# A change to a kernel

A Trainium2 kernel in Tile. Each change is traced through the code before it is run; then its result is given, and at the end why.

## The inputs

From the reference program:

~~~python
kernel_name = 'mk_conv_seq_d2_conv_nchw256_6d8f5b'
~~~

The reference program's inputs, by name, type and shape:

~~~text
x: float32 [4, 256, 64, 64]
L0_conv_wq: float32 [32, 256]
L0_conv_bq: float32 [32]
L0_conv_wk: float32 [32, 256]
L0_conv_bk: float32 [32]
L0_conv_wv: float32 [256, 256]
L0_conv_bv: float32 [256]
L0_conv_gamma: float32 [1]
L1_conv_gn1_w: float32 [256]
L1_conv_gn1_b: float32 [256]
L1_conv_f_w: float32 [96, 256]
L1_conv_f_b: float32 [96]
L1_conv_v_w: float32 [96, 256]
L1_conv_v_b: float32 [96]
L1_conv_proj_w: float32 [256, 96]
L1_conv_proj_b: float32 [256]
L1_conv_sim_alpha: float32 []
L1_conv_sim_beta: float32 []
L1_conv_ls1: float32 [256]
L1_conv_gn2_w: float32 [256]
L1_conv_gn2_b: float32 [256]
L1_conv_mlp_w1: float32 [1024, 256]
L1_conv_mlp_b1: float32 [1024]
L1_conv_mlp_w2: float32 [256, 1024]
L1_conv_mlp_b2: float32 [256]
L1_conv_ls2: float32 [256]
L1_conv_dw_w: float32 [256]
L1_conv_dw_g: float32 [256]
L1_conv_dw_b: float32 [256]
L1_conv_dw_m: float32 [256]
L1_conv_dw_v: float32 [256]
L1_conv_pw_w: float32 [256, 256]
L1_conv_pw_g: float32 [256]
L1_conv_pw_b: float32 [256]
L1_conv_pw_m: float32 [256]
L1_conv_pw_v: float32 [256]
~~~

## The kernel

This version passes the check below. Parts that the changes do not touch are left out, as marked.

~~~python
from contextlib import ExitStack
import concourse.bass as bass
import concourse.tile as tile
from concourse import mybir
from concourse.masks import make_identity
from concourse._compat import with_exitstack
F32 = mybir.dt.float32
AF = mybir.ActivationFunctionType
ALU = mybir.AluOpType
AX = mybir.AxisListType
P = 128
B, C, H, W = 4, 256, 64, 64
N = H * W
KC = C // P
NB = 512
NBLK = N // NB
XT = 1024
D = 32
HEADS, HD = 4, 24
ED = HEADS * HD
HID = 4 * C
GN_EPS = 1e-5
BN_EPS = 1e-3
L2_EPS = 1e-12
RG, GRP = 4, N // NB
LEAD, SLOTS = 10, 10
PC = [
# ... lines 28 to 30 left out
PV = {"b1": 0, "f_b": 8, "bq": 9, "bk": 10, "alpha": 11, "beta": 12, "gamma": 13}
NPV = 14
K_H4, K_H64, K_BD, K_POOL = 0, 4, 68, 164
NK = 676
@with_exitstack
def attention_then_cluster_block(
    ctx: ExitStack,
    tc: tile.TileContext,
    x: bass.AP,
    wqk: bass.AP,
    wv: bass.AP,
    wfv: bass.AP,
    wproj: bass.AP,
    w1: bass.AP,
    w2: bass.AP,
    wpw: bass.AP,
    pc: bass.AP,
# ... lines 48 to 52 left out
):
    nc = tc.nc
    PSUM = bass.MemoryType.PSUM
    const = ctx.enter_context(tc.tile_pool(name="const", bufs=1))
    big = ctx.enter_context(tc.tile_pool(name="big", bufs=1))
    spool = ctx.enter_context(tc.tile_pool(name="spool", bufs=N // XT + SLOTS))
    swap = ctx.enter_context(tc.tile_pool(name="swap", bufs=1))
    work = ctx.enter_context(tc.tile_pool(name="work", bufs=2))
    small = ctx.enter_context(tc.tile_pool(name="small", bufs=2))
    ps_s = ctx.enter_context(tc.tile_pool(name="ps_s", bufs=2, space=PSUM))
    ps_a = ctx.enter_context(tc.tile_pool(name="ps_a", bufs=1, space=PSUM))
    ps_m = ctx.enter_context(tc.tile_pool(name="ps_m", bufs=2, space=PSUM))
    dram = ctx.enter_context(tc.tile_pool(name="dram", bufs=2, space=bass.MemoryType.DRAM))
    def everywhere(dst, rows, name):
        d = dram.tile([NB], F32, tag="row", name=f"row_{name}")
        nc.sync.dma_start(out=d.rearrange("(a b) -> a b", b=D), in_=rows)
        nc.sync.dma_start(out=dst, in_=d.partition_broadcast(P))
    def load_x(b, t, dma=nc.sync):
        xb = x[b].rearrange("(k p) h w -> p k (h w)", p=P)
        xt = spool.tile([P, KC, XT], F32, tag="s", name=f"x_{b}_{t}")
        for k in range(KC):
            dma.dma_start(out=xt[:, k, :], in_=xb[:, k, t * XT : (t + 1) * XT])
        return xt
    def loaded(name, ap, shape):
        t = const.tile(shape, F32, name=name)
        nc.sync.dma_start(out=t, in_=ap)
        return t
    xs0 = [load_x(0, 0)]
    wqk_s = const.tile([P, KC, 2, D], F32, name="wqk_s")
    for k in range(KC):
        nc.scalar.dma_start(out=wqk_s[:, k], in_=wqk[k * P : (k + 1) * P, :, :D])
    bqk_s = const.tile([P, 2], F32, name="bqk_s")
    xs0.append(load_x(0, 1, nc.scalar))
    for r in range(RG):
        nc.scalar.dma_start(
            out=bqk_s[r * D : (r + 1) * D, :], in_=pv[:D, PV["bq"] : PV["bq"] + 2]
        )
    wv_s = loaded("wv_s", wv.rearrange("(k p) m -> p k m", p=P), [P, KC, C])
    gbv = const.tile([P, KC], F32, name="gbv")
    nc.sync.dma_start(out=gbv, in_=bv.rearrange("(k p) -> p k", p=P))
    xs0 += [load_x(0, t) for t in range(2, N // XT)]
    pv_s = loaded("pv_s", pv, [P, NPV])
    pc_s = loaded("pc_s", pc.rearrange("(k p) n -> p k n", p=P), [P, KC, len(PC)])
    h64 = loaded("h64", consts[:, K_H64:K_BD], [P, 64])
    pool_w = const.tile([P, 8, 32], F32, name="pool_w")
    nc.gpsimd.memset(pool_w, 0.0)
    nc.sync.dma_start(
        out=pool_w[:, :, :16], in_=consts[:, K_POOL : K_POOL + P].rearrange("p (j s) -> p j s", j=8)
    )
    own_w = {}
    def load_mix(b):
        own_w["mix"] = swap.tile([P, KC, 2, 2 * ED + 32], F32, tag="mix", name=f"mix_{b}")
        for f in range(2):
            nc.sync.dma_start(
                out=own_w["mix"][:, :, f, 16 : 16 + 2 * ED],
                in_=wfv.rearrange("(k p) m -> p k m", p=P),
            )
    load_mix("first")
    fvb = const.tile([P, 2 * ED], F32, name="fvb")
    nc.sync.dma_start(out=fvb[:, ED:], in_=v_b.partition_broadcast(P))
    wproj_s = const.tile([ED + 1, C], F32, name="wproj_s")
    nc.sync.dma_start(out=wproj_s[:ED], in_=wproj)
    ipb = PC.index("proj_b")
    nc.sync.dma_start(out=wproj_s[ED:, :], in_=pc[:, ipb : ipb + 1].rearrange("c o -> o c"))
    wpw_s = loaded("wpw_s", wpw.rearrange("(k p) m -> p k m", p=P), [P, KC, C])
    pw_q = [wpw_s[:, k, h * P : (h + 1) * P] for k in range(KC) for h in range(2)]
    nc.gpsimd.tensor_tensor(pw_q[1], pw_q[1], pw_q[3], ALU.add)
    nc.gpsimd.tensor_scalar(pw_q[3], pw_q[3], -1.0, None, ALU.mult)
    ident = const.tile([P, P], F32, name="ident")
    make_identity(nc, ident)
    ones = const.tile([P, P], F32, name="ones")
    nc.gpsimd.memset(ones, 1.0)
    avg = const.tile([P, P], F32, name="avg")
    nc.gpsimd.memset(avg, 1.0 / P)
    left = const.tile([P, P], F32, name="left")
    nc.vector.tensor_tensor(left, ident, avg, ALU.subtract)
    rank = const.tile([P, 4], F32, name="rank")
    for m in range(4):
        nc.gpsimd.memset(rank[:, m : m + 1], 4.0 - m)
    def par(name, k=None):
        i = PC.index(name)
        return pc_s[:, :, i] if k is None else pc_s[:, k, i : i + 1]
    def pvc(name, p=P, off=0):
        i = PV[name] + off
        return pv_s[:p, i : i + 1]
    def rsqrt(dst, src, eps, meanwhile=lambda: None):
        nc.vector.tensor_scalar(dst, src, eps, None, ALU.add)
        nc.scalar.activation(dst, dst, AF.Sqrt)
        meanwhile()
        nc.vector.reciprocal(dst, dst)
    dw_d = const.tile([P, KC], F32, name="dw_d")
    dw_e = const.tile([P, KC], F32, name="dw_e")
    pw_s = const.tile([P, KC], F32, name="pw_s")
    pw_e = const.tile([P, KC], F32, name="pw_e")
    lsb1 = const.tile([P, KC], F32, name="lsb1")
    ab = const.tile([P, 2], F32, name="ab")
    wf_t = const.tile([ED, C], F32, name="wf_t")
    fb_w = pv_s[:ED, PV["f_b"] : PV["f_b"] + 1].to_broadcast([ED, P])
    def load_mlp(b):
        w1_s = own_w["w1"] = swap.tile([P, KC, HID], F32, tag="w1", name=f"w1_{b}")
        w2_s = own_w["w2"] = swap.tile([P, HID // P, C], F32, tag="w2", name=f"w2_{b}")
        nc.sync.dma_start(out=w1_s, in_=w1.rearrange("(k p) m -> p k m", p=P))
        nc.sync.dma_start(out=w2_s, in_=w2.rearrange("(k p) m -> p k m", p=P))
        own_w["q"] = [
            w1_s[:, k, h * HID // 2 : (h + 1) * HID // 2] for k in range(KC) for h in range(2)
        ]
    def turn_mlp():
        _, w_cd, _, w_d = own_w["q"]
        nc.gpsimd.tensor_tensor(w_cd, w_cd, w_d, ALU.add)
        nc.gpsimd.tensor_scalar(w_d, w_d, -1.0, None, ALU.mult)
    def derived():
# ... lines 164 to 177 left out
        tps = ps_m.tile([P, NB], F32, tag="m", name="wf_p")
        for k in range(KC):
            nc.tensor.transpose(
                tps[:ED, k * P : (k + 1) * P], own_w["mix"][:, k, 0, 16 : 16 + ED], ident
            )
        nc.tensor.matmul(tps[:, C : C + ED], fb_w, ident[:ED, :ED], start=True, stop=True)
        nc.vector.tensor_copy(wf_t, tps[:ED, :C])
        nc.vector.tensor_copy(fvb[:, :ED], tps[:, C : C + ED])
    gab = const.tile([P, 2 * KC], F32, name="gab")
    probe = const.tile([P, 1], F32, name="probe")
    nc.gpsimd.memset(probe, 1.0)
    def table(f):
        nc.scalar.activation(probe, probe, f)
    def group_norm(b, which, stats, fill, between=lambda: None, meanwhile=lambda: None):
        nm = f"{which}_{b}"
        mv = small.tile([P, 2], F32, tag="mv", name=f"mv_{nm}")
        nc.vector.bn_aggr(mv, stats.rearrange("p i s -> p (i s)"))
        ps1 = ps_a.tile([P, NB], F32, tag="a0", name=f"gnm_{nm}")
        nc.tensor.matmul(ps1[:, 0:1], left, mv[:, 0:1], start=True, stop=True)
        nc.tensor.matmul(ps1[:, 1:2], avg, mv[:, 0:1], start=True, stop=True)
        fill(1)
        dv = small.tile([P, 2], F32, tag="dv", name=f"dv_{nm}")
# ... lines 200 to 205 left out
        ps2 = ps_a.tile([P, NB], F32, tag="a1", name=f"gnv_{nm}")
        nc.tensor.matmul(ps2[:, 0:1], avg, mv[:, 1:2], start=True, stop=True)
        rstd = small.tile([P, 1], F32, tag="rstd", name=f"rstd_{nm}")
        rsqrt(rstd, ps2[:, 0:1], GN_EPS, meanwhile)
        fill(3 if which == "gn1" else 2)
        ga = small.tile([P, KC], F32, tag="ga", name=f"ga_{nm}")
        gb = small.tile([P, KC], F32, tag="gb", name=f"gb_{nm}")
# ... lines 213 to 215 left out
    def block(tiles, k, nb):
        o = (nb % 2) * NB
        return tiles[nb // 2][:, k, o : o + NB]
    class Parts:
        pass
    def attention(b, xs):
        own = {}
        stats = small.tile([P, 2 * NBLK, 6], F32, tag="stats", name=f"st1_{b}")
        cells = small.tile([P, KC, NBLK, 4], F32, tag="cells", name=f"cells_{b}")
        qs, slots, mxs, accs, tops, rdens, ts = {}, {}, {}, {}, {}, {}, {}
        def k_half(i):
            if i == 0:
                own["k"] = big.tile([P, GRP, P], F32, tag="k", name=f"k_{b}")
            ps = ps_m.tile([P, 2, 2, P], F32, tag="m", name=f"kp_{b}_{i}")
            for t in range(2):
                for k in range(KC):
                    for r in range(RG):
                        nc.tensor.matmul(
                            ps[r * D : (r + 1) * D, t],
                            wqk_s[:, k, 1],
                            xs[2 * i + t][:, k].rearrange("p (g r n) -> p r g n", g=2, r=RG)[:, r],
                            start=(k == 0),
                            stop=(k == KC - 1),
                        )
            nc.scalar.activation(
                own["k"][:, 4 * i : 4 * i + 4, :].rearrange("p (t g) n -> p t g n", t=2),
                ps,
                AF.Identity,
# ... lines 244 to 246 left out
        def v_half(i):
            if i == 0:
                own["v"] = big.tile([P, N // P, C], F32, tag="v", name=f"v_{b}")
            if i % 2 == 0:
                vps[0] = ps_m.tile([P, 2, C], F32, tag="m", name=f"vp_{b}_{i // 2}")
# ... lines 252 to 260 left out
            if i % 2:
                nc.scalar.copy(own["v"][:, i - 1 : i + 1, :], vps[0])
        def v_pair(i):
            v_half(2 * i)
            v_half(2 * i + 1)
        def q_four(i):
            ps = ps_m.tile([P, NB], F32, tag="m", name=f"qp_{b}_{i}")
            for k in range(KC):
                for r in range(RG):
                    nc.tensor.matmul(
                        ps[r * D : (r + 1) * D],
                        wqk_s[:, k, 0],
                        block(xs, k, 4 * i + r),
                        start=(k == 0),
                        stop=(k == KC - 1),
                    )
            own["q"] = work.tile([P, NB], F32, tag="q4", bufs=1, name=f"q4_{b}_{i}")
            nc.scalar.activation(own["q"], ps, AF.Identity, bias=bqk_s[:, 0:1])
        def q_block(nb, dma=nc.scalar):
            qs[nb] = work.tile([P, NB], F32, tag="q", name=f"q_{b}_{nb}")
            r = nb % 4
            for g in range(RG):
                dma.dma_start(
                    out=qs[nb][g * D : (g + 1) * D], in_=own["q"][r * D : (r + 1) * D]
                )
        def score(u, hooks=None, later=None):
            nb, g = divmod(u, GRP)
            q_s, k_s = qs[nb], own["k"]
            pool, tag = (swap, "w1") if u % (SLOTS + 1) == SLOTS else (spool, "s")
            s = slots[u] = pool.tile([P, RG, NB], F32, tag=tag, name=f"s_{b}_{u}")
            halves = [
                ps_s.tile([P, 2, NB], F32, tag="s", name=f"sc_{b}_{u}_{h}") for h in range(2)
            ]
            for r in range(RG):
                rows = slice(r * D, (r + 1) * D)
                nc.tensor.matmul(
                    halves[r // 2][:, r % 2, :], k_s[rows, g, :], q_s[rows, :], start=True, stop=True
                )
            if g == 0:
                tops[nb] = work.tile([P, 2, NB], F32, tag="top", bufs=1, name=f"top_{b}_{nb}")
            top = tops[nb]
            if hooks is not None:
                nc.scalar.copy(s[:, 0:2, :], halves[0])
                hooks.append(lambda: nc.scalar.copy(s[:, 2:4, :], halves[1]))
                for h in range(1 if g == 0 else 0, 2):
                    for i in range(2):
                        later.append(
                            lambda h=h, i=i: nc.vector.tensor_tensor(
                                top[:, i], s[:, i] if g == 0 else top[:, i], s[:, 2 * h + i], ALU.max
                            )
                        )
                return
            nc.scalar.copy(s[:, 0:2, :], halves[0])
            if g == 0:
                nc.vector.tensor_tensor(top, halves[1], s[:, 0:2, :], ALU.max)
            else:
                nc.vector.tensor_tensor(top, halves[1], top, ALU.max)
            nc.scalar.copy(s[:, 2:4, :], halves[1])
            if g:
                nc.vector.tensor_tensor(top, halves[0], top, ALU.max)
        def fold(nb):
            top = tops[nb]
            nc.vector.tensor_tensor(top[:, 0], top[:, 0], top[:, 1], ALU.max)
        def across(nb, tag="w2"):
            top = tops.pop(nb)
            tp = ps_m.tile([P, 4, P], F32, tag="m", name=f"tt_{b}_{nb}")
            for j in range(4):
                nc.tensor.transpose(tp[:, j, :], top[:, 0, j * P : (j + 1) * P], ident)
            mx = small.tile([P, 4], F32, tag="mx", name=f"mx_{b}_{nb}")
            nc.vector.tensor_reduce(mx, tp, AX.X, ALU.max)
            dg = work.tile([P, 4, P], F32, tag=tag, bufs=1, name=f"dg_{b}_{nb}")
            nc.vector.tensor_tensor(
                dg,
                ident.unsqueeze(1).to_broadcast([P, 4, P]),
                mx.unsqueeze(2).to_broadcast([P, 4, P]),
                ALU.mult,
            )
            return dg
        def spare():
            if "w2" not in own:
                own["w2"] = swap.tile([P, 7, P], F32, tag="w2", name=f"few_{b}")
                nc.gpsimd.memset(own["w2"][:, :3], 0.0)
            return own["w2"]
        def reduced(src, flipped, low, op):
            nc.vector.transpose(flipped, src)
            nc.vector.tensor_reduce(
                low[:, :16], flipped.rearrange("p (c n) -> p c n", n=D), AX.X, op
            )
            four = low[:D, D : D + 64].rearrange("p (r c) -> p r c", r=4)
            for r in range(4):
                nc.vector.tensor_copy(four[:, r], low[r * D : (r + 1) * D, :16])
            one = low[:D, 3 * D : 4 * D]
            nc.vector.tensor_reduce(
                one[:, :16], low[:D, D : D + 64].rearrange("p (r c) -> p c r", r=4), AX.X, op
            )
            return one
        def rows(one, low, dst, name):
            nc.vector.transpose(low[:D, :D], one)
            everywhere(dst, low[:16, :D], name)
        def highest(nb):
            top = tops.pop(nb)
            low = spare()[:, nb % 2]
            one = reduced(top[:, 0], top[:, 1], low, ALU.max)
            mb = work.tile([P, NB], F32, tag="w2", bufs=1, name=f"mr_{b}_{nb}")
            rows(one, low, mb, f"mx_{b}_{nb}")
            return mb
        def known(nb, mb):
            mxs[nb] = ps_m.tile([P, NB], F32, tag="m", name=f"mb_{b}_{nb}")
            nc.scalar.copy(mxs[nb], mb)
        def spread(nb, dg):
            mxs[nb] = ps_m.tile([P, NB], F32, tag="m", name=f"mb_{b}_{nb}")
            nc.tensor.matmul(
                mxs[nb], ones, dg.rearrange("p j n -> p (j n)"), start=True, stop=True
            )
        def exps(u):
            nb, g = divmod(u, GRP)
            s = slots[u]
            if g == 0:
                accs[nb] = work.tile([P, 2, NB], F32, tag="acc", bufs=1, name=f"acc_{b}_{nb}")
            acc = accs[nb]
            for h in range(2):
                sh = s[:, 2 * h : 2 * h + 2, :]
                nc.vector.tensor_tensor(
                    sh, sh, mxs[nb].unsqueeze(1).to_broadcast([P, 2, NB]), ALU.subtract
                )
                nc.scalar.activation(sh, sh, AF.Exp)
            if g == 0:
                nc.gpsimd.tensor_tensor(acc, s[:, 0:2], s[:, 2:4], ALU.add)
            else:
                for h in range(2):
                    nc.gpsimd.tensor_tensor(acc, acc, s[:, 2 * h : 2 * h + 2], ALU.add)
        def weigh(u, av, quarter):
            g = u % GRP
            for c in range(KC):
                nc.tensor.matmul(
                    av[c],
                    own["v"][:, RG * g + quarter, c * P : (c + 1) * P],
                    slots[u][:, quarter, :],
                    start=(g == 0 and quarter == 0),
                    stop=(g == GRP - 1 and quarter == RG - 1),
                )
        def gather(nb):
            acc = accs.pop(nb)
            rdens[nb] = work.tile([P, NB], F32, tag="rden", bufs=1, name=f"rden_{b}_{nb}")
            nc.gpsimd.tensor_tensor(rdens[nb], acc[:, 0], acc[:, 1], ALU.add)
        def clear(nb, av):
            ts[nb] = work.tile([P, KC, NB], F32, tag="t", bufs=1, name=f"t_{b}_{nb}")
            nc.scalar.activation(ts[nb][:, 0], av[0], AF.Identity, scale=pvc("gamma"))
            nc.vector.tensor_scalar(ts[nb][:, 1], av[1], pvc("gamma"), None, ALU.mult)
        def total(nb):
            few = spare()
            low = few[:, 2]
            flipped = few[:, 3:].rearrange("p a n -> p (a n)")
            one = reduced(rdens[nb], flipped, low, ALU.add)
            nc.vector.reciprocal(one[:, :16], one[:, :16])
            rows(one, low, rdens[nb], f"rd_{b}_{nb}")
        def add(nb):
            t_s, rden = ts.pop(nb), rdens.pop(nb)
            nc.gpsimd.tensor_tensor(
                t_s, t_s, rden.unsqueeze(1).to_broadcast([P, KC, NB]), ALU.mult
            )
            o = (nb % 2) * NB
            yb = xs[nb // 2][:, :, o : o + NB]
            nc.gpsimd.tensor_tensor(yb, yb, t_s, ALU.add)
        def seen(nb):
            for c in range(KC):
                nc.vector.bn_stats(stats[:, 2 * nb + c, :], block(xs, c, nb))
        def pooled(nb):
            o = (nb % 2) * NB
            nc.vector.tensor_reduce(
                cells[:, :, nb, :],
                xs[nb // 2][:, :, o : o + NB].rearrange("p k (h a w) -> p k a h w", h=8, a=4),
                AX.XY,
                ALU.add,
            )
        units = NBLK * GRP
        half = {}
        def alone():
# ... lines 439 to 442 left out
            for i in range(4):
                v_pair(i)
            for u in range(GRP):
                if u == RG - 1:
                    k_half(1)
                hooks, maxima = [], []
                score(u, hooks, maxima)
                for f in hooks + maxima:
                    f()
                v_pair(u + 4)
            fold(0)
            for i in range(GRP + 4, GRP + 6):
                v_pair(i)
            half["dg"] = across(0)
            v_pair(GRP + 6)
            spread(0, half["dg"])
            v_pair(GRP + 7)
            exps(0)
            score(GRP)
        def maximum():
            half["dg"] = across(0, "t")
        def first():
            spread(0, half["dg"])
        at = {(u, 0): u + LEAD for u in range(units - LEAD)}
        if b:
            for i in range(6):
                del at[i, 0]
            at.update({divmod((14 * i + 10) // 5, RG): GRP + i for i in range(8)})
        else:
            for i in range(6):
                del at[i, 0]
            at.update({divmod(3 * i + 2, RG): GRP + 1 + i for i in range(7)})
        def due(u, quarter):
            p = at.get((u, quarter))
            if p is not None:
                score(p)
                if p % GRP == GRP - 1:
                    fold(p // GRP)
        def weighting(ahead, fill, early):
            mb, av = None, None
            biased = {u: (i // KC, i % KC) for i, u in enumerate((3, 4, 5, 6, 20, 28, 36, 44))}
            for u in range(units):
                nb, g = divmod(u, GRP)
                more = nb + 1 < NBLK
                if g == 0:
                    av = [
                        ps_a.tile([P, NB], F32, tag=f"a{c}", name=f"av{c}_{b}_{nb}")
                        for c in range(KC)
                    ]
                if g + 1 < GRP:
                    exps(u + 1)
                else:
                    gather(nb)
                p = u + LEAD
                if u == units - 4:
                    load_mix(b)
# ... lines 499 to 502 left out
                if p - units > 1:
                    ahead()
                if g == GRP - 1 and more:
                    exps(u + 1)
                weigh(u, av, 0)
                due(u, 1)
                weigh(u, av, 1)
                if nb:
                    if g == 0:
                        total(nb - 1)
                    elif g == 3:
                        add(nb - 1)
                    elif g == 5:
                        seen(nb - 1)
                    elif g == 7:
                        pooled(nb - 1)
                due(u, 2)
                weigh(u, av, 2)
                if g == GRP - 2 and more:
                    known(nb + 1, mb)
                due(u, 3)
                if g == GRP - 3 and more:
                    mb = highest(nb + 1)
                weigh(u, av, 3)
                if u == 1:
                    early()
                if u in biased:
                    t, c = biased[u]
                    nc.scalar.activation(
                        xs[t][:, c], xs[t][:, c], AF.Identity, bias=gbv[:, c : c + 1]
                    )
                if u == 2 * GRP + 1:
                    q_four(1)
                if g == 3 and nb + 2 < NBLK:
                    q_block(nb + 2)
                if g == GRP - 1 and more:
                    clear(nb, av)
            nb = NBLK - 1
            table(AF.Sqrt)
            den = ps_m.tile([P, NB], F32, tag="m", name=f"den_{b}_{nb}")
            for j in range(4):
                nc.tensor.matmul(
                    den[j * D : (j + 1) * D, :P],
                    ones[:, :D],
                    rdens[nb][:, j * P : (j + 1) * P],
                    start=True,
                    stop=True,
                )
            fill(2)
            t_s = work.tile([P, KC, NB], F32, tag="t", bufs=1, name=f"t_{b}_{nb}")
            rec = t_s[:, 1, :P]
            nc.vector.reciprocal(rec, den[:, :P])
            inv = ps_m.tile([P, NB], F32, tag="m", name=f"inv_{b}_{nb}")
            for j in range(4):
                nc.tensor.matmul(
                    inv[:, j * P : (j + 1) * P],
                    ident[:, j * D : j * D + 1].to_broadcast([P, P]),
                    rec,
                    start=True,
                    stop=True,
                )
            rden = rdens[nb]
            nc.scalar.copy(rden, inv)
            fill(6)
            for c in range(KC):
                yb = block(xs, c, nb)
                nc.vector.tensor_tensor(t_s[:, c], av[c], rden, ALU.mult)
                nc.vector.scalar_tensor_tensor(
                    yb, t_s[:, c], pvc("gamma"), yb, ALU.mult, ALU.add
                )
            seen(nb)
            return stats, cells, lambda: pooled(nb)
        parts = Parts()
        parts.xs, parts.alone, parts.weighting = xs, alone, weighting
        parts.score, parts.fold, parts.q_block = score, fold, q_block
        parts.maximum, parts.first, parts.exps = maximum, first, exps
        parts.projections = [lambda i=i: v_half(i) for i in range(N // P)]
        parts.projections[26:26] = [lambda: k_half(1)]
        parts.projections[16:16] = [lambda: k_half(0), lambda: q_four(0)]
        return parts
    h64_q = h64[:ED].rearrange("p (q h m) -> p q h m", q=4, h=HEADS)
    def cluster(b, ys, stats, cells, rest, fill, gelu, nxt, maxima):
        pool = small.tile([P, KC, 4, 4], F32, tag="pool", bufs=1, name=f"pool_{b}")
        def pooling():
            rows = cells.rearrange("p k (r two) a -> p k r two a", two=2)
            nc.vector.tensor_tensor(pool, rows[:, :, :, 0], rows[:, :, :, 1], ALU.add)
            nc.vector.tensor_scalar(pool, pool, 1.0 / 256, None, ALU.mult)
        ga, gb = group_norm(b, "gn1", stats, fill, rest, pooling)
        xns, mix = {}, own_w["mix"]
        def norm(nb):
            xns[nb] = xn = work.tile(
                [P, KC, NB], F32, tag=("t", "acc")[nb % 2], bufs=1, name=f"xn1_{b}_{nb}"
            )
            for k in range(KC):
                dst = xn[:, k, :].rearrange("p (f h w) -> p f h w", f=2, h=8)
                src = block(ys, k, nb).rearrange("p (h f w) -> p f h w", h=8, f=2)
                a, s = ga[:, k : k + 1], gb[:, k : k + 1]
                if nb < 2 and k == 0:
                    nc.vector.tensor_scalar(dst, src, a, s, ALU.mult, ALU.add)
                else:
                    nc.scalar.activation(dst, src, AF.Identity, scale=a, bias=s)
        for k in range(KC):
            nc.vector.tensor_scalar(
                pool[:, k], pool[:, k], ga[:, k : k + 1], gb[:, k : k + 1], ALU.mult, ALU.add
            )
        pcen = ps_a.tile([P, NB], F32, tag="a0", name=f"pcen_{b}")
        for k in range(KC):
            nc.tensor.matmul(
                pcen[:ED, :16],
                mix[:, k, 0, 16 : 16 + ED],
                pool[:, k].rearrange("p r a -> p (r a)"),
                start=(k == 0),
                stop=(k == KC - 1),
            )
        cen = small.tile([P, 2, 2, 2, 2], F32, tag="cen", bufs=1, name=f"cen_{b}")
# ... lines 618 to 626 left out
        scr = work.tile([P, 2 * NB], F32, tag="top", bufs=1, name=f"scr_{b}")
        bests = [scr[:, f * 64 : (f + 1) * 64] for f in range(2)]
        rc, crn = scr[:, P : P + 64], scr[:, P + 64 : 2 * P]
        sums = scr[:, 2 * P : 2 * P + ED]
# ... lines 631 to 642 left out
        wc = ps_a.tile([P, 4, 64], F32, tag="a1", name=f"wc_{b}")
        lens = ps_a.tile([P, NB], F32, tag="a0", name=f"len_{b}")
        nc.tensor.matmul(lens[:, :64], ones[:ED], cbd[:ED, 1], start=True, stop=True)
        for k in range(KC):
            nc.tensor.matmul(
                wc[:, k, :], wf_t[:, k * P : (k + 1) * P], cbd[:ED, 0], start=True, stop=True
            )
        nc.tensor.matmul(wc[:, 2, :], fb_w, cbd[:ED, 0], start=True, stop=True)
        rsqrt(crn, lens[:, :64], L2_EPS)
        crn_f = crn.rearrange("p (a f s) -> p f a s", a=2, f=2)
# ... lines 653 to 659 left out
        dot_b = small.tile([P, 64], F32, tag="dotb", bufs=1, name=f"dotb_{b}")
# ... lines 661 to 663 left out
        vf = [
            spool.tile([P, 2, 4, 2 * ED], F32, tag="s", name=f"vf_{b}_{i}") for i in range(4)
        ]
        prns = [small.tile([P, 64], F32, tag="prn", name=f"prn_{b}_{f}") for f in range(2)]
        sgs = [
            work.tile([P, NB // 2], F32, tag=f"w{f}", bufs=1, name=f"sg_{b}_{f}") for f in range(2)
        ]
        sim = spool.tile([P, 8, 4, 32], F32, tag="s", name=f"sim_{b}")
        nc.gpsimd.memset(sim[:, :, :, 16:], 0.0)
        nc.gpsimd.memset(sim[:, :, :, 16:17], 1.0)
        def folded(t):
            return t.rearrange("p (q j s) -> p q j s", q=2, j=8)
        def quad(t):
            return t.rearrange("p (c m) -> p c m", m=4)
        def over_m(t):
            return t.unsqueeze(2).to_broadcast([P, 64, 4])
        def similar(f):
            sg = sgs[f]
            rsqrt(prns[f], prns[f], L2_EPS, lambda: table(AF.Gelu_apprx_tanh))
            nc.vector.tensor_tensor(quad(sg), quad(sg), over_m(prns[f]), ALU.mult)
            nc.scalar.activation(sg, sg, AF.Tanh, scale=ab[:, 0:1], bias=ab[:, 1:2])
            if f == 0:
                gelu(0)
                table(AF.Sqrt)
        def affine(f):
            nc.vector.tensor_scalar(sgs[f], sgs[f], 0.5, 0.5, ALU.mult, ALU.add)
        def largest(f):
            sg, o, best = sgs[f], oh[:, f * 256 : (f + 1) * 256], bests[f]
            nc.vector.tensor_reduce(best, quad(sg), AX.X, ALU.max)
            nc.vector.tensor_tensor(quad(o), quad(sg), over_m(best), ALU.is_equal)
            nc.vector.tensor_tensor(
                quad(o), quad(o), rank.unsqueeze(1).to_broadcast([P, 64, 4]), ALU.mult
            )
            nc.vector.tensor_reduce(best, quad(o), AX.X, ALU.max)
            nc.vector.tensor_tensor(quad(o), quad(o), over_m(best), ALU.is_equal)
        def weights(f):
            s = sim[:, :, 2 * f : 2 * f + 2, :16].rearrange("p j q s -> p q j s")
            nc.vector.tensor_tensor(
                s, folded(sgs[f]), folded(oh[:, f * 256 : (f + 1) * 256]), ALU.mult
            )
        later = {6: lambda: similar(0)}
        def count(f):
            nc.vector.tensor_reduce(
                bests[0].rearrange("p (q s) -> p q s", q=4)[:, 2 * f : 2 * f + 2],
                folded(oh[:, f * 256 : (f + 1) * 256]).rearrange("p q j s -> p q s j"),
                AX.X,
                ALU.add,
            )
        def heads(nb):
            fh, o = nb // 4, nb % 4
            f = vf[nb // 2][:, nb % 2, :, :ED]
            (nc.gpsimd if nb < NBLK - 1 else nc.vector).tensor_tensor(f, f, f, ALU.mult)
            nc.vector.tensor_reduce(
                prns[fh].rearrange("p (q j h) -> p q j h", q=2, j=8)[:, :, 2 * o : 2 * o + 2],
                f.rearrange("p (g j) (h e) -> p g j h e", g=2, h=HEADS),
                AX.X,
                ALU.add,
            )
        for nb in range(NBLK):
            fh, o = nb // 4, nb % 4
            if 1 < nb + 1 < NBLK:
                norm(nb + 1)
            if nb in later:
                later[nb]()
            xn = xns.pop(nb)
            ps = ps_s.tile([P, 2, 2, C], F32, tag="s", name=f"fv_{b}_{nb}")
# ... lines 730 to 756 left out
        agg_p = ps_a.tile([P, NB], F32, tag="a0", name=f"agg_{b}")
        def summed(w, first):
            for j in range(8):
                for q in range(4):
                    nc.tensor.matmul(
                        agg_p[q * 32 : (q + 1) * 32, :ED],
                        w(j, q),
                        vf[2 * (q // 2) + j // 4][:, (j // 2) % 2, 2 * (q % 2) + j % 2, ED:],
                        start=(first and j == 0),
                        stop=(not first and j == 7),
                    )
        fill(2)
        heads(NBLK - 1)
        similar(1)
        fill(2)
        summed(lambda j, q: pool_w[:, j], True)
        gelu(1)
        fill(4)
# ... lines 775 to 780 left out
        weights(1)
        summed(lambda j, q: sim[:, j, q, :], False)
        count(0)
        count(1)
        cnt_p = ps_a.tile([P, NB], F32, tag="a1", name=f"cnt_{b}")
        nc.tensor.matmul(cnt_p[:ED, :64], ones[:, :ED], bests[0], start=True, stop=True)
        nc.scalar.copy(sums, agg_p[:, :ED])
        nc.vector.tensor_scalar(rc[:ED], cnt_p[:ED, :64], 1.0, None, ALU.add)
        nc.vector.reciprocal(rc[:ED], rc[:ED])
        nc.vector.tensor_tensor(rc[:ED], rc[:ED], h64[:ED], ALU.mult)
        sim_t = work.tile([P, 2, NB], F32, tag="t", bufs=1, name=f"simt_{b}")
        def turned(hb):
            tp = ps_s.tile([P, 2, NB], F32, tag="s", name=f"tp_{b}_{hb}")[:, 0, :]
            for j in range(4):
                nc.tensor.transpose(
                    tp[:, j * P : (j + 1) * P],
                    sim[:, 4 * hb + j].rearrange("p q s -> p (q s)"),
                    ident,
                )
            nc.scalar.copy(sim_t[:, hb], tp)
        turned(0)
        aggt = ps_a.tile([P, NB], F32, tag="a1", name=f"aggt_{b}")
# ... lines 803 to 812 left out
        gp = ps_a.tile([P, NB], F32, tag="a0", name=f"gp_{b}")
        nc.tensor.matmul(
            gp[:, :C],
            agg[: ED + 1].rearrange("p q s -> p (q s)"),
            wproj_s,
            start=True,
            stop=True,
        )
        g_s = work.tile([P, C], F32, tag="acc", bufs=1, name=f"g_{b}")
        nc.scalar.copy(g_s, gp[:, :C])
        fill(1)
        stats2 = small.tile([P, 2 * NBLK, 6], F32, tag="stats", name=f"st2_{b}")
        pieces = {}
        def seen(hb, c):
            for q in range(4):
                nc.vector.bn_stats(stats2[:, 4 * q + 2 * hb + c, :], pieces[hb, c, q])
        def products(*jobs):
            for (hb, c, q), bank in jobs:
                rows = slice(q * 32, (q + 1) * 32)
                nc.tensor.matmul(
                    bank,
                    g_s[rows, c * P : (c + 1) * P],
                    sim_t[rows, hb, :],
                    start=True,
                    stop=True,
                )
            for (hb, c, q), bank in jobs:
# ... lines 840 to 851 left out
                else:
                    add = work.tile(
# ... lines 854 to 859 left out
        def pair(hb, c, q):
            two = ps_s.tile([P, 2, NB], F32, tag="s", name=f"op_{b}_{hb}_{c}_{q}")
            return [((hb, c, q + i), two[:, i, :]) for i in range(2)]
        def single(hb, c, q):
            return (hb, c, q), ps_a.tile(
                [P, NB], F32, tag=f"a{q % 2}", name=f"op_{b}_{hb}_{c}_{q}"
            )
# ... lines 867 to 874 left out
        seen(1, 1)
        if not nxt:
            fill(6)
            return stats2
        nxt.q_block(0, nc.sync)
        fill(4)
        copies = []
        nxt.score(0, copies, maxima)
        copies.pop()()
        return stats2
    def late_block(b, y, gab):
        nb = NBLK - 1
        ob = out[b].rearrange("(k p) h w -> p k (h w)", p=P)
        held = {}
        def begin():
            held["x"] = spool.tile([P, 2, KC, NB], F32, tag="s", name=f"xl_{b}")
            held["y"] = spool.tile([P, 2, KC, NB], F32, tag="s", name=f"yl_{b}")
# ... lines 892 to 902 left out
        def hidden(j):
            return held["h", j // 4][:, j % 4]
        def first(j, k):
            if k == 0:
                if j % 4 == 0:
                    held["h", j // 4] = spool.tile([P, 4, NB], F32, tag="s", name=f"hl_{b}_{j}")
                held["p"] = ps_m.tile([P, NB], F32, tag="m", name=f"hlp_{b}_{j}")
            x = held["x"]
            nc.tensor.matmul(
                held["p"],
                own_w["w1"][:, k, j * P : (j + 1) * P],
                x[:, 1, 0] if k and j >= 4 else x[:, 0, k],
                start=(k == 0),
                stop=(k == KC - 1),
# ... lines 917 to 919 left out
        def gelu(i):
            for j in range(4 * i, 4 * i + 4):
                nc.scalar.activation(hidden(j), hidden(j), AF.Gelu_apprx_tanh)
        def second(j, c):
            if j == 0:
                held["a", c] = ps_m.tile([P, NB], F32, tag="m", name=f"mol_{b}_{c}")
            nc.tensor.matmul(
                held["a", c],
                own_w["w2"][:, j, c * P : (c + 1) * P],
                hidden(j),
                start=(j == 0),
                stop=(j == HID // P - 1),
            )
            if j == HID // P - 1:
                t = work.tile([P, NB], F32, tag=f"w{c}", bufs=1, name=f"tl_{b}_{c}")
# ... lines 935 to 946 left out
        def last(c, k):
            if k == 0:
                held["p"] = ps_m.tile([P, NB], F32, tag="m", name=f"pwl_{b}_{c}")
            x = held["x"]
            nc.tensor.matmul(
                held["p"],
                pw_q[2 * k + c],
                held["y"][:, 1, 0] if k and c else x[:, 1, k],
                start=(k == 0),
                stop=(k == KC - 1),
            )
            if k:
# ... lines 959 to 964 left out
                )
                nc.sync.dma_start(out=ob[:, c, nb * NB : (nb + 1) * NB], in_=x[:, 0, c])
        todo = [lambda j=j, k=k: first(j, k) for j in range(8) for k in range(KC)]
        todo += [lambda j=j, c=c: second(j, c) for j in range(8) for c in range(KC)]
        todo += [lambda: None]
        todo += [lambda c=c, k=k: last(c, k) for c in range(KC) for k in range(KC)]
        return begin, todo, gelu
    h_n = HID // P // 2
    def quarters_w2():
        t = own_w["w2"]
        return t[:, :h_n, :P], t[:, h_n:, :P], t[:, :h_n, P:], t[:, h_n:, P:]
    def turn_w2(b, kept):
        a11, _, a21, a22 = quarters_w2()
        w7 = work.tile([P, h_n, P], F32, tag="rden", bufs=1, name=f"w2_7_{b}")
        nc.gpsimd.tensor_tensor(w7, a21, a11, ALU.subtract)
        s1 = work.tile([P, h_n, P], F32, tag="q", name=f"w2_1_{b}") if kept else a21
        nc.gpsimd.tensor_tensor(s1, a21, a22, ALU.subtract)
        s2 = work.tile([P, h_n, P], F32, tag="q", name=f"w2_2_{b}")
        nc.gpsimd.tensor_tensor(s2, s1, a11, ALU.subtract)
        return s1, s2, w7
    def mlp(b, ys, stats2, fill, nxt, blocks, turned, maxima):
        W_A, W_CD, W_B, W_D = own_w["q"]
        w2_s = own_w["w2"]
        a11_s, a12_s, a21_s, a22_s = quarters_w2()
        s1_s, s2_s, w7_s = turned
        w_bcd, w_bac, w_abcd = (
            work.tile([P, HID // 2], F32, tag=f"w{i}", bufs=1, name=f"{n}_{b}")
# ... lines 992 to 996 left out
        few = swap.tile([P, h_n + 3, P], F32, tag="mix", name=f"w2_3_{b}")
        w3_s, (pw_bcd, pw_bac, pw_abcd) = few[:, :h_n], (few[:, h_n + i] for i in range(3))
        nc.gpsimd.tensor_tensor(w3_s, s2_s, a12_s, ALU.add)
        ga, gb = group_norm(
            b, "gn2", stats2, fill, meanwhile=lambda: table(AF.Gelu_apprx_tanh)
        )
        ob = out[b].rearrange("(k p) h w -> p k (h w)", p=P)
        pairs = {}
        HB = NB // 2
        def norm(nb, eng):
            pairs[nb] = pr = spool.tile([P, 2, KC, NB], F32, tag="s", name=f"xn2_{b}_{nb}")
            def scaled(k):
                nc.vector.tensor_scalar(
                    pr[:, 0, k, :],
                    block(ys, k, nb),
                    ga[:, k : k + 1],
                    gb[:, k : k + 1],
                    ALU.mult,
                    ALU.add,
                )
            def parts():
                rest = factors(eng, pr[:, 0], pr[:, 1])
                scaled(0)
                if nb == 0:
                    next(rest)
                scaled(1)
                yield
                yield from rest
# ... lines 1025 to 1027 left out
        def quarters(t):
            return t[:, 0, :HB], t[:, 0, HB:], t[:, 1, :HB], t[:, 1, HB:]
        def last(nb, beside, eng):
            zs = pairs.pop(nb)
            eng.tensor_tensor(zs[:, 0, 1], zs[:, 1, 0], zs[:, 1, 1], ALU.subtract)
            if beside:
                ps = [
                    ps_m.tile([P, NB], F32, tag="m", name=f"pw{c}_{b}_{nb}") for c in range(KC)
                ]
            else:
                two = ps_s.tile([P, 2, NB], F32, tag="s", name=f"pw_{b}_{nb}")
                ps = [two[:, c, :] for c in range(KC)]
            for c in range(KC):
                for k in range(KC):
                    nc.tensor.matmul(
                        ps[c],
                        pw_q[2 * k + c],
                        zs[:, 0, 1] if k and c else zs[:, 1, k],
                        start=(k == 0),
                        stop=(k == KC - 1),
                    )
            for c in range(KC):
                rectified(c, zs[:, 0, c], ps[c])
                leave(nb, c, zs[:, 0, c])
        def rectified(c, o_s, src):
            nc.scalar.activation(
                o_s, src, AF.Relu, scale=pw_s[:, c : c + 1], bias=pw_e[:, c : c + 1]
            )
        def leave(nb, c, o_s):
            nc.sync.dma_start(out=ob[:, c, nb * NB : (nb + 1) * NB], in_=o_s)
        def factors(eng, src, dst):
            e, f, g, h = quarters(src)
            t2, t4, t3, _ = quarters(dst)
            yield eng.tensor_tensor(f, f, e, ALU.subtract)
            yield eng.tensor_tensor(t2, h, f, ALU.subtract)
            yield eng.tensor_tensor(t3, e, t2, ALU.subtract)
            yield eng.tensor_tensor(t4, t2, g, ALU.subtract)
        def left_factors():
            yield nc.gpsimd.tensor_tensor(pw_abcd, pw_q[1], pw_q[0], ALU.subtract)
            yield nc.gpsimd.tensor_tensor(pw_bac, pw_abcd, pw_q[3], ALU.add)
            yield nc.gpsimd.tensor_tensor(pw_bcd, pw_q[2], pw_abcd, ALU.subtract)
        for _ in norm(0, nc.vector):
            pass
        def product(out, w, j, x):
            nc.tensor.matmul(out, w[:, j * P : (j + 1) * P], x, start=True, stop=True)
        def second(nb, acc, hs, j):
            for i, c in ((0, 0), (1, 0), (1, 1), (0, 1)):
                jj = j + h_n * i
                yield nc.tensor.matmul(
                    acc[c],
                    w2_s[:, jj, c * P : (c + 1) * P],
                    hs[:, i],
                    start=(j == 0 and i == c),
                    stop=(j == h_n - 1 and i != c),
                )
        def second_by_seven(nb, acc, hs, j, own, ahead):
            h1, h2, h3, h4 = quarters(hs)
            one, end = j == 0, j == h_n - 1
            x, y, z, w = acc
            def q(bank, half, a, t, start=False, stop=False):
                return nc.tensor.matmul(
                    bank[:, half * HB : (half + 1) * HB], a[:, j], t, start=start, stop=stop
                )
# ... lines 1091 to 1111 left out
        def early(nb, acc):
            yb = block(ys, 0, nb)
            nc.scalar.copy(quarters(pairs[nb][:, 1])[0], acc[1][:, :HB])
            nc.vector.scalar_tensor_tensor(yb, acc[0], par("ls2", 0), yb, ALU.mult, ALU.add)
        def first(nb, j, todo, slots, meanwhile=lambda: None):
            hs = work.tile([P, 2, NB], F32, tag=("t", "acc")[j % 2], bufs=1, name=f"hs_{b}_{nb}_{j}")
            def gelu(i, src):
                nc.scalar.activation(
                    src, src, AF.Gelu_apprx_tanh, bias=pvc("b1", P, j + 4 * (i > 1))
                )
            ws = [
                w[:, j * P : (j + 1) * P] for w in (W_A, w_abcd, W_CD, w_bac, w_bcd, W_B, W_D)
            ]
            seven(f"{nb}_{j}", ws, pairs[nb][:, 0], pairs[nb][:, 1], quarters(hs), gelu, todo, slots, meanwhile)
            return hs
        def pointwise(nb):
            zs = pairs.pop(nb)
            outs, spent = quarters(zs[:, 1]), quarters(zs[:, 0])
            dst = outs[0], spent[0], spent[2], outs[3]
            def done(i, src):
                c = i // 2
                rectified(c, outs[i], src)
                if i % 2 == 0:
                    leave(nb, c, zs[:, 1, c])
            ws = (pw_q[0], pw_abcd, pw_q[1], pw_bac, pw_bcd, pw_q[2], pw_q[3])
            seven(f"{nb}_pw", ws, zs[:, 1], zs[:, 0], dst, done, iter(()), (0,) * 4)
        def seven(n, ws, src, sums, dst, act, todo, slots, meanwhile=lambda: None):
# ... lines 1139 to 1142 left out
            def banks(i):
                return ps_s.tile([P, 2, NB], F32, tag="s", name=f"h{i}_{b}_{n}")
            def plus(dst, ps, term):
                nc.vector.tensor_tensor(dst, ps, term, ALU.add)
                if drips:
                    drips.pop(0)()
            def mo(i):
                for _ in range(slots[i]):
                    next(todo, None)
            def product(out, w, x):
                nc.tensor.matmul(out, w, x, start=True, stop=True)
# ... lines 1154 to 1185 left out
            def relu(c):
                nc.scalar.activation(
                    pairs[nb][:, 1, c, :],
                    block(ys, c, nb),
                    AF.Relu,
                    scale=dw_d[:, c : c + 1],
                    bias=dw_e[:, c : c + 1],
                )
            def scaled(y, term, c):
                nc.vector.scalar_tensor_tensor(y, term, par("ls2", c), y, ALU.mult, ALU.add)
# ... lines 1196 to 1221 left out
        hooks, drips = [], []
        def hook():
            while hooks:
                hooks.pop(0)()
        def rest():
            if maxima:
                maxima.pop(0)()
        acc, todo, slots = None, iter(()), (0,) * 4
        own = ahead = iter(())
        at = {(u, 3): u for u in range(1, 7)} | {(7, 2): 7}
# ... lines 1232 to 1234 left out
        for nb in range(blocks):
            end = nb == blocks - 1
            for j in range(4):
# ... lines 1238 to 1245 left out
                if j == 0:
                    if nb:
                        rectify = finish(nb - 1, acc)
                    acc = [
                        ps_a.tile([P, NB], F32, tag=f"a{c}", name=f"mo{c}_{b}_{nb}")
                        for c in range(KC)
                    ]
                    if not end:
                        acc += [
                            ps_m.tile([P, NB], F32, tag="m", name=f"mo{c}_{b}_{nb}")
# ... lines 1256 to 1289 left out
        for _ in range(2):
# ... lines 1291 to 1297 left out
        for _ in todo:
# ... lines 1299 to 1305 left out
        if blocks < NBLK:
            y = []
            for k in range(KC):
                y.append(work.tile([P, NB], F32, tag=f"w{k}", bufs=1, name=f"y_{b}_{k}"))
# ... lines 1310 to 1313 left out
    def filler(todo):
        def fill(n):
            for _ in range(min(n, len(todo))):
                todo.pop(0)()
        return fill
# ... lines 1319 to 1325 left out
            def ahead():
                if nxt and len(xs1) < N // XT:
                    xs1.append(load_x(b + 1, len(xs1)))
                elif late and not begun:
                    begun.append(begin())
# ... lines 1331 to 1338 left out
def _laid_out(i):
    import numpy as np
    f = np.float32
    def T(a):
        return np.ascontiguousarray(np.asarray(a).T)
    l0 = {k[len("L0_conv_") :]: np.asarray(v) for k, v in i.items() if k.startswith("L0_conv_")}
    l1 = {k[len("L1_conv_") :]: np.asarray(v) for k, v in i.items() if k.startswith("L1_conv_")}
    wqk = np.zeros((C, 2, P), f)
# ... lines 1347 to 1362 left out
    cst[:ED, K_H64 : K_H64 + 64] = np.tile(np.repeat(h4, 4, axis=1), (1, 4))
# ... lines 1364 to 1384 left out
def kernel(**inputs):
# ... lines 1386 to 1389 left out
    for name, a in _laid_out(inputs).items():
        arrays[f"in_{name}"] = a
        args.append(
            nc.dram_tensor(f"in_{name}", a.shape, mybir.dt.from_np(a.dtype), kind="ExternalInput").ap()
        )
    args.append(nc.dram_tensor("out_0", (B, C, H, W), F32, kind="ExternalOutput").ap())
# ... lines 1396 to 1400 left out
~~~

## The check

Each version is built for the chip and then run in the instruction-level simulator with its race detector on. The run must end, and the outputs must be finite and agree with the reference within bounds. A version can fail by a data race, a semaphore race, a deadlock, NaN or inf, wrong values, a read of memory that it has not written, or a refusal by the build. The simulator fills memory that was never written with NaN and refuses most reads of bytes that still belong to an earlier tile. Tile gives a tile its slot at its first write; tiles of one tag take their slots in the order in which the code first writes them, while other ready work may be reordered; a deadlock over slots is found when the kernel is built.

## Change 1, to the kernel above

~~~diff
--- before.py
+++ after.py
@@ -283,7 +283,32 @@
                 dma.dma_start(
                     out=qs[nb][g * D : (g + 1) * D], in_=own["q"][r * D : (r + 1) * D]
                 )
-        def score(u, hooks=None, later=None):
+        def score_half(v, h):
+            nb, g = divmod(v, GRP)
+            cols = slice(h * NB // 2, (h + 1) * NB // 2)
+            if v not in slots:
+                pool, tag = (swap, "w1") if v % (SLOTS + 1) == SLOTS else (spool, "s")
+                slots[v] = pool.tile([P, RG, NB], F32, tag=tag, name=f"s_{b}_{v}")
+            two = [
+                ps_m.tile([P, 2, NB // 2], F32, tag="m", name=f"sh_{b}_{v}_{h}_{i}")
+                for i in range(2)
+            ]
+            for r in range(RG):
+                rows = slice(r * D, (r + 1) * D)
+                nc.tensor.matmul(
+                    two[r // 2][:, r % 2, :],
+                    own["k"][rows, g, :],
+                    qs[nb][rows, cols],
+                    start=True,
+                    stop=True,
+                )
+            top = tops[nb][:, :, cols]
+            def leave():
+                for i in range(2):
+                    nc.scalar.copy(slots[v][:, 2 * i : 2 * i + 2, cols], two[i])
+                    nc.vector.tensor_tensor(top, two[i], top, ALU.max)
+            return leave
+        def score(u, hooks=None, later=None, beside=None):
             nb, g = divmod(u, GRP)
             q_s, k_s = qs[nb], own["k"]
             pool, tag = (swap, "w1") if u % (SLOTS + 1) == SLOTS else (spool, "s")
@@ -299,6 +324,7 @@
             if g == 0:
                 tops[nb] = work.tile([P, 2, NB], F32, tag="top", bufs=1, name=f"top_{b}_{nb}")
             top = tops[nb]
+            leave = score_half(*beside) if beside else lambda: None
             if hooks is not None:
                 nc.scalar.copy(s[:, 0:2, :], halves[0])
                 hooks.append(lambda: nc.scalar.copy(s[:, 2:4, :], halves[1]))
@@ -318,6 +344,7 @@
             nc.scalar.copy(s[:, 2:4, :], halves[1])
             if g:
                 nc.vector.tensor_tensor(top, halves[0], top, ALU.max)
+            leave()
         def fold(nb):
             top = tops[nb]
             nc.vector.tensor_tensor(top[:, 0], top[:, 0], top[:, 1], ALU.max)
@@ -338,7 +365,7 @@
             return dg
         def spare():
             if "w2" not in own:
-                own["w2"] = swap.tile([P, 7, P], F32, tag="w2", name=f"few_{b}")
+                own["w2"] = swap.tile([P, 15, P], F32, tag="w2", name=f"few_{b}")
                 nc.gpsimd.memset(own["w2"][:, :3], 0.0)
             return own["w2"]
         def reduced(src, flipped, low, op):
@@ -361,12 +388,12 @@
             top = tops.pop(nb)
             low = spare()[:, nb % 2]
             one = reduced(top[:, 0], top[:, 1], low, ALU.max)
-            mb = work.tile([P, NB], F32, tag="w2", bufs=1, name=f"mr_{b}_{nb}")
+            if nb % 2:
+                mb = work.tile([P, NB], F32, tag="w2", bufs=1, name=f"mr_{b}_{nb}")
+            else:
+                mb = spare()[:, 7:11].rearrange("p a n -> p (a n)")
             rows(one, low, mb, f"mx_{b}_{nb}")
-            return mb
-        def known(nb, mb):
-            mxs[nb] = ps_m.tile([P, NB], F32, tag="m", name=f"mb_{b}_{nb}")
-            nc.scalar.copy(mxs[nb], mb)
+            mxs[nb] = mb
         def spread(nb, dg):
             mxs[nb] = ps_m.tile([P, NB], F32, tag="m", name=f"mb_{b}_{nb}")
             nc.tensor.matmul(
@@ -410,7 +437,7 @@
         def total(nb):
             few = spare()
             low = few[:, 2]
-            flipped = few[:, 3:].rearrange("p a n -> p (a n)")
+            flipped = few[:, 3:7].rearrange("p a n -> p (a n)")
             one = reduced(rdens[nb], flipped, low, ALU.add)
             nc.vector.reciprocal(one[:, :16], one[:, :16])
             rows(one, low, rdens[nb], f"rd_{b}_{nb}")
@@ -472,14 +499,22 @@
             for i in range(6):
                 del at[i, 0]
             at.update({divmod(3 * i + 2, RG): GRP + 1 + i for i in range(7)})
+        beside = {}
+        for nb in range(2, NBLK):
+            p = GRP * nb
+            for i in range(6):
+                del at[p + i - LEAD, 0]
+            for i in (0, 3):
+                at[p + i + 1 - LEAD, 0], beside[p + i] = p + i, (p + i + 1, 0)
+                at[p + i + 2 - LEAD, i == 0], beside[p + i + 2] = p + i + 2, (p + i + 1, 1)
         def due(u, quarter):
             p = at.get((u, quarter))
             if p is not None:
-                score(p)
+                score(p, beside=beside.get(p))
                 if p % GRP == GRP - 1:
                     fold(p // GRP)
         def weighting(ahead, fill, early):
-            mb, av = None, None
+            av = None
             biased = {u: (i // KC, i % KC) for i, u in enumerate((3, 4, 5, 6, 20, 28, 36, 44))}
             for u in range(units):
                 nb, g = divmod(u, GRP)
@@ -518,11 +553,9 @@
                         pooled(nb - 1)
                 due(u, 2)
                 weigh(u, av, 2)
-                if g == GRP - 2 and more:
-                    known(nb + 1, mb)
                 due(u, 3)
                 if g == GRP - 3 and more:
-                    mb = highest(nb + 1)
+                    highest(nb + 1)
                 weigh(u, av, 3)
                 if u == 1:
                     early()
~~~

### Trace

1. The diff, in order.
 - New `score_half(v, h)`: two `ps_m` tiles of tag "m", each `[P, 2, 256]` fp32. It adds four matmuls, two scalar copies into `slots[v]` and two maxima into `tops[nb]`.
 - `score` gains `beside`, calls `score_half` after `top` exists, and calls `leave()` at its end.
 - `few_` in `swap` tag "w2" grows from 7 to 15 rows of 128 fp32.
 - `highest` puts `mb` in work tag "w2" for odd blocks and in `few[:, 7:11]` for even ones, and sets `mxs[nb] = mb`. `known` goes.
 - `total` narrows `flipped` to `few[:, 3:7]`.
 - `at` is rewritten for blocks 2 to 7, and `beside` is filled. `due` passes it on. `weighting` drops `mb` and `known`.

2. Schedule, with GRP = 8, LEAD = 10. For nb = 2, p = 16: keys (6,0) to (11,0) are deleted. All exist, since the earlier deletions cover u = 0..5 only. New entries are (7,0): 16 with (17,0), (8,1): 18 with (17,1), (10,0): 19 with (20,0), (11,0): 21 with (20,1). The key `(8, True)` equals `(8, 1)`. Units 22 and 23 keep (12,0) and (13,0). For nb = 7, p = 56: keys (46,0) to (51,0) go, and (47,0), (48,1), (50,0), (51,0) come. Every unit of 16..63 is produced once, the half units in two parts.

3. Is every score ready before its use? `fold(2)` follows score 23 at (13,0); `highest(2)` runs later at u = 13, g = 5. `exps(16)` is at u = 15. Both halves of unit 17 end at (8,1). The order in the code holds. The call to `due(u, 0)` lies in lines left out of `weighting`; its position in u is taken from the schedule alone.

4. Could slots run short? `spool` has 4 + 10 = 14 buffers, four held by x, and `swap` "w1" takes units with u % 11 == 10. At (7,0) units 7..17 are live: eleven, of which unit 10 sits in "w1", so ten in `spool`. At (15,0) units 15..25 are live, with 21 in "w1". At (10,0) they are 10..20, with 10 in "w1". The half units 17, 20, 25, 28, 33, 36, 41, 44, 49, 52, 57, 60 are never 10 modulo 11. First writes go 16, then 17 in `leave`. Nothing waits on its own successor.

5. Is `top` written before `leave` reads it? For score 16, g == 0, `nc.vector.tensor_tensor(top, halves[1], s[:, 0:2, :], ALU.max)` writes all of `[P, 2, 512]`; `leave()` comes last and takes `top[:, :, cols]` against `two[i]`, both `[P, 2, 256]`. `cols` is 0:256 or 256:512. Each vector operation has one PSUM input. The values match: row group r lands in `slots[v][:, r, cols]`.

6. Does the enlarged `few_` fit? 15 × 128 × 4 = 7,680 bytes, while `w2_s` of the same tag is 8 × 256 × 4 = 8,192 bytes. The slot does not grow.

7. Is `mb` intact through its block? Even `mb` is written whole by the broadcast DMA in `everywhere` before `exps` reads it, and is rewritten only by `highest(nb + 2)` at u = 8(nb+1) + 5, after the last `exps` of block nb at u = 8nb + 6. Odd `mb` has a fresh work tile at the same distance. `flipped` now ends at row 7, so `total` cannot write over rows 7:11. The subtract has two SBUF inputs, both starting at partition 0, which avoids the hang condition for inputs in different quadrants.

8. Can the "m" tag deadlock? Its two buffers go to `two[0]` and `two[1]`. `mxs[0]` from `spread` is last read by `exps(7)`, written at u = 6, before (7,0). `known` no longer holds one. `q_four(1)` at u = 17 falls between the groups at (16,1) and (18,0), after the `leave` of the first. No cycle shows.

9. The new matmuls. In `score_half`, `own["k"][rows, g, :]` and `qs[nb][rows, cols]` start at partition 32r, so r = 0, 1, 2, 3 are four different row tiles of the array. The outputs are `two[r // 2][:, r % 2, :]`. A `two` tile is 2 × 256 × 4 = 2,048 bytes, exactly one bank. So r = 0 writes bytes 0..1023 of that bank and r = 1 writes bytes 1024..2047 of the same bank, on all 128 partitions. Likewise r = 2 and 3 share the other bank.

10. Does anything order r = 0 against r = 1? Both are matmuls on the tensor queue, issued one after the other, with no reader between. The Trainium skill's TensorE page states that small-K matmuls in distinct row groups run concurrently, starting about 4 ns apart, while streaming 256 columns takes over 100 ns; completion in order does not keep them apart. The skill's PSUM page states that two TensorE writes from different row tiles of one tiling mode into one bank and quadrant raise a collision even at different addresses, with 4 or more fp32 columns enough. Here there are 256. Tile gives two tensor instructions only queue order, so it adds no wait between them.

11. Does the older `score` meet the same case? There `halves[r // 2][:, r % 2, :]` has 512 fp32 columns per r, so each row tile has its own bank: two tiles of two banks for four values of r. `products` gives each q a separate bank too, through `pair` and `single`. The halved width is what folds two row tiles into one bank.

12. Might the `start=True` flags cause a further fault? r = 1 clears the bits of r = 0's bank, not its data, and neither accumulates afterwards, so values alone would survive in serial execution.

13. Weighing: schedule, slots, sizes and the moved maxima close. The one open fault is the bank shared by row tiles 0 and 1 (and 2 and 3), met at every half score from (7,0) on, with nothing ordering the writes. The forecast is a PSUM bank conflict, reported as a race; the remaining doubt is whether the check counts overlapping row tiles with disjoint columns.

Verdict before the run: it fails with a data race (chance of passing: 14 in 100).

### Result

The version failed with a data race.

~~~text
PsumBankConflict: PSUM bank conflict (core 0): PE WRITE(sh_0_17_0_0_684) and the earlier PE WRITE(sh_0_17_0_0_684) both use PSUM bank 6, partitions 0-31, and nothing orders them: the earlier instruction is PE instruction #237 and engine PE is only synchronized with PE instructions through #216. PSUM collision: two Tensor Engine matmuls from different row tiles (stationary operands at SBUF partitions 0 and 32, tiling mode 32x128) write the same PSUM bank quadrant (partitions 0-127 and 0-127) without ordering. The PE array runs different row tiles of one tiling mode concurrently; on trn2 this is NRT error 1004 (PSUM_COLLISION) at 4 or more fp32 columns per matmul and silently wrong sums at 1-2 columns.
Prior Instruction I-686 :  PE Matmult out=[dt.float32@sh_0_17_0_0_684_set:[[512, 128], [1, 256]]] in=[dt.float32@q_0_2_586_set:[[512, 32], [1, 256]], dt.float32@k_0_159_set+128:[[1024, 32], [1, 128]]] start_tensor_calc=True stop_tensor_calc=True tile_size=(32, 128) tile_position=(0, 0) 
Current Instruction I-687 :  PE Matmult out=[dt.float32@sh_0_17_0_0_684_set+256:[[512, 128], [1, 256]]] in=[dt.float32@q_0_2_586_set+16384:[[512, 32], [1, 256]], dt.float32@k_0_159_set+32896:[[1024, 32], [1, 128]]] start_tensor_calc=True stop_tensor_calc=True tile_size=(32, 128) tile_position=(32, 0)  update:S[PE_49]+=2
~~~

## Trying a fix

Steps 9 and 10 found this fault. The pair is r = 0 and r = 1 of unit 17's half 0: I-686 at offset 0 and I-687 at offset 256, both in bank 6. A repair can give concurrent row tiles separate banks within `ps_m`'s two buffers; splitting by row group does.

~~~diff
--- before.py
+++ after.py
@@ -286,26 +286,25 @@
         def score_half(v, h):
             nb, g = divmod(v, GRP)
-            cols = slice(h * NB // 2, (h + 1) * NB // 2)
             if v not in slots:
                 pool, tag = (swap, "w1") if v % (SLOTS + 1) == SLOTS else (spool, "s")
                 slots[v] = pool.tile([P, RG, NB], F32, tag=tag, name=f"s_{b}_{v}")
             two = [
-                ps_m.tile([P, 2, NB // 2], F32, tag="m", name=f"sh_{b}_{v}_{h}_{i}")
+                ps_m.tile([P, NB], F32, tag="m", name=f"sh_{b}_{v}_{h}_{i}")
                 for i in range(2)
             ]
-            for r in range(RG):
+            for r in range(2 * h, 2 * h + 2):
                 rows = slice(r * D, (r + 1) * D)
                 nc.tensor.matmul(
-                    two[r // 2][:, r % 2, :],
+                    two[r % 2],
                     own["k"][rows, g, :],
-                    qs[nb][rows, cols],
+                    qs[nb][rows, :],
                     start=True,
                     stop=True,
                 )
-            top = tops[nb][:, :, cols]
+            top = tops[nb]
             def leave():
                 for i in range(2):
-                    nc.scalar.copy(slots[v][:, 2 * i : 2 * i + 2, cols], two[i])
-                    nc.vector.tensor_tensor(top, two[i], top, ALU.max)
+                    nc.scalar.copy(slots[v][:, 2 * h + i, :], two[i])
+                    nc.vector.tensor_tensor(top[:, i], two[i], top[:, i], ALU.max)
             return leave
         def score(u, hooks=None, later=None, beside=None):
~~~

Half h now computes row groups 2h and 2h + 1 over all 512 columns, one full bank each, so concurrent row tiles never share a bank. The next half takes those banks only after the copy and maximum have read them. Both halves together write all four groups of `slots[v]`, and `top[:, i]` receives every candidate. Bank count and tile sizes stay. The remaining risk is a second fault in the moved maxima or in the schedule around left-out lines. Chance of passing: 87 in 100.

The patched version passed the check.

The pass bears out the cause, and the patch cures the fault: each of the two row tiles in a half score now fills a bank of its own. The schedule, the enlarged `few_` and the uncopied maxima ran with it. The column split becomes a split by row groups, so a half score runs two row tiles instead of four; the patched version was not run on a chip. No other printed place needs the mend. Separate banks are one repair, not the only one: a wait between the two row tiles would also have met the rule.

## Why change 1 failed

The deciding rule, in the message and on the Trainium skill's PSUM page, is that two unordered matmuls from different row tiles of one tiling mode must not write one PSUM bank and quadrant, even at different columns.

Before the change, `score` kept it by the width of `halves`: 512 fp32 for each r fill a bank.

A chip would meet the collision too: 256 columns are far above the 4 at which the collision is an error (not run on a chip).

The trace in hindsight. The forecast was right. Steps 9 and 10 decided it: the first by the byte count of a `two` tile, the second by the missing order between row tiles. Step 3 took the place of `due(u, 0)` from the schedule alone, because the lines with that call are left out, and the `products` remark in step 11 rests on printed `pair` and `single`, while their calls are left out. The failing run settled the last doubt: disjoint columns do count. The patched version then ran to the end with the change's schedule and its reuse of `mb`, and the check found no slot deadlock and no second fault behind the collision, as steps 4, 7 and 8 expected.

To carry over. When a change narrows or packs the outputs of matmuls that run on different row tiles of the array, recount the bytes per row tile: two row tiles of one tiling mode with only queue order between them must not write one PSUM bank and quadrant, even at disjoint columns.
